# A change to a kernel

A Trainium2 kernel in raw Bass. Each change is traced through the code before it is run; then its result is given, and at the end why.

## The inputs

From the reference program:

~~~python
kernel_name = 'mk_sandwich_d1_jaxref_r4_f09347'
_drawn_inputs = setup_inputs
def setup_inputs(seed: int=0):
    np.random.seed(seed)
    _w = jnp.asarray
    def _L0_attn_setup():
        import jax, jax.numpy as jnp
        import numpy as np
        B, L, D, H = (4, 1024, 512, 16)
        HD = D // H
        EPS = 1e-09
        def phi(x):
            return jax.nn.elu(x) + 1.0
        key = jax.random.key(seed)
        k1, k2, k3 = jax.random.split(key, 3)
        x = jax.random.normal(k1, (B, L, D), dtype=jnp.float32)
        W_qkv = jax.random.normal(k2, (3 * D, D), dtype=jnp.float32) * D ** (-0.5)
        W_out = jax.random.normal(k3, (D, D), dtype=jnp.float32) * D ** (-0.5)
        return {'x': x, 'W_qkv': W_qkv, 'W_out': W_out}
    _L0_attn_in = _L0_attn_setup()
    def _L0_ffn_setup():
        import jax, jax.numpy as jnp
        import numpy as np
        GROUP_SIZE = 64
        def ternary_quant(w_fp32, g=GROUP_SIZE):
            w = w_fp32.astype(jnp.bfloat16)
            w_g = w.reshape(-1, g)
            scale = jnp.clip(jnp.mean(jnp.abs(w_g), axis=-1, keepdims=True), 1e-08, None)
            q = jnp.clip(jnp.round(w_g / scale), -1, 1)
            w_hat = (q * scale).reshape(w.shape)
            return w + jax.lax.stop_gradient(w_hat - w)
        def rms_norm(x):
            eps = jnp.finfo(x.dtype).eps.astype(jnp.float32)
            xf = x.astype(jnp.float32)
            inv = jax.lax.rsqrt(jnp.mean(xf * xf, axis=-1, keepdims=True) + eps)
            return (xf * inv).astype(x.dtype)
        key = jax.random.key(seed)
        k1, k2, k3 = jax.random.split(key, 3)
        B, S, D = (2, 512, 512)
        H = 4 * D
        x = jax.random.normal(k1, (B, S, D), dtype=jnp.float32).astype(jnp.bfloat16)
        w_gate_up = jax.random.normal(k2, (2 * H, D), dtype=jnp.float32) * 0.02
        w_proj = jax.random.normal(k3, (D, H), dtype=jnp.float32) * 0.02
        return {'x': x, 'w_gate_up': w_gate_up, 'w_proj': w_proj}
    _L0_ffn_in = _L0_ffn_setup()
    _d = {'L0_attn_x': _L0_attn_in['x'], 'L0_attn_W_qkv': _L0_attn_in['W_qkv'], 'L0_attn_W_out': _L0_attn_in['W_out'], 'L0_ffn_w_gate_up': _L0_ffn_in['w_gate_up'], 'L0_ffn_w_proj': _L0_ffn_in['w_proj']}
    _x0 = _d['L0_attn_x']
    _d['L0_attn_x'] = jax.random.normal(jax.random.fold_in(jax.random.key(seed), 1), (4, 1024, 512), dtype=_x0.dtype)
    del _x0
    return _d
def setup_inputs(seed=0):
    import zlib
    import numpy as np
    out = dict(_drawn_inputs(seed))
    spreads = {}
    factors = {}
    for name, (base, spread) in spreads.items():
        noise = np.random.default_rng([zlib.crc32(name.encode()), seed]).standard_normal(out[name].shape)
        drawn = base * np.exp(spread * noise) if base else spread * noise
        out[name] = jnp.asarray(drawn.astype(out[name].dtype))
    for name, factor in factors.items():
        out[name] = (out[name] * factor).astype(out[name].dtype)
    return out
~~~

## The kernel

This version passes the check below. Parts that the changes do not touch are left out, as marked.

~~~python
from contextlib import ExitStack
import concourse.bass as bass
from concourse import mybir
F32 = mybir.dt.float32
F32R = mybir.dt.float32r
BF16 = mybir.dt.bfloat16
FP16 = mybir.dt.float16
ALU = mybir.AluOpType
ACT = mybir.ActivationFunctionType
AX_X = mybir.AxisListType.X
P = 128
EPS_LN = 1e-5
# ... lines 13 to 21 left out
def sandwich_kernel(nc, x_in, w_qkv, w_out, w_gu, w_proj, out):
    B, L, D = x_in.shape
    FF = w_proj.shape[1]
    KD = D // P
    N = 512
    NT = N // P
    NC = B * L // N
    NG = 3 * KD
    MT = FF // P
# ... lines 31 to 37 stand in the diff
    ctx = ExitStack()
    with ctx:
        base = (nc.sbuf_base + 31) // 32 * 32
        limit = nc.sbuf_usable_end
        place = {"at": base}
        def sb(name, shape, dt, offset=None):
# ... lines 44 to 52 left out
        def sem(name):
            return ctx.enter_context(nc.semaphore(name))
# ... lines 55 to 62 left out
        acc = sb("acc", [P, N], F32)
        acc_b = sb("acc_b", [P, N], F32)
# ... lines 65 to 70 left out
        at_outt = place["at"]
# ... lines 72 to 78 left out
        tk = sb("tk", [P, 2, N], F32)
        tr = sb("tr", [P, 2, N], F32)
        ts = sb("ts", [P, 2, N], F32)
        at_ht = place["at"]
        ht = sb("ht", [P, 2, N], F32)
        at_x3t_b = place["at"]
        x3t_b = sb("x3t_b", [P, 2, KD, N], FP16)
        xnt_b = sb("xnt_b", [P, 2, KD, N], F32R, at_wproj)
# ... lines 87 to 92 stand in the diff
            return set_c if s == 2 else (tq, tk, tr, ts)
        def xnt_of(c):
            return xnt_b if c == 1 else xnt
# ... lines 96 to 106 stand in the diff
        diag = sb("diag", [P, 2, P], BF16)
        row_max = sb("row_max", [P, MT, 2], F32)
        row_bound = sb("row_bound", [P, MT], F32)
        shrink = sb("shrink", [P, MT], F32)
# ... lines 111 to 125 left out
        x3t_last = sb("x3t_last", [P, 2, KD, N], FP16, at_outt)
        raw_a = [sb(f"raw_a{j}", [P, 3, D], F32, at_wproj + 4 * j * 3 * D) for j in range(KD)]
        raw_a.append(sb("raw_out", [P, KD, D], F32, at_wproj + 4 * KD * 3 * D))
        BATCHES = [("gu", 0), ("gu", 1)]
        for i in range(MT // 2):
            BATCHES += [("gu", m) for m in (2 * i + 2, 2 * i + 3) if m < MT] + [("proj", i)]
        NBATCH = len(BATCHES)
# ... lines 133 to 139 stand in the diff
        QW = 2 * N
        QG = QW // GROUP
        RAW = 3
        PARTS = 1
        RING = 6
        raw_q = sb("raw_q", [P, RAW, N], F32)
        gsc = sb("gsc", [P, RING, QG], BF16)
        grs = sb("grs", [P, RING, QG, 2], F32)
# ... lines 148 to 152 left out
        ps = [ctx.enter_context(nc.psum_tensor(f"bank{b}", [P, N], F32)) for b in range(8)]
        setup_done = sem("setup_done")
        raw_a_in = [sem(f"raw_a_in{i}") for i in range(KD + 1)]
        raw_q_in = [sem(f"raw_q_in{i}") for i in range(RAW)]
# ... lines 157 to 175 left out
        q_out = sem("q_out")
# ... lines 177 to 184 left out
        xt_hi, xt_lo = sem("xt_hi"), sem("xt_lo")
# ... lines 186 to 200 left out
        out_done = sem("out_done")
        o_kept = sem("o_kept")
        ln2_x = sem("ln2_x")
# ... lines 204 to 206 left out
        x3t_hi, x3t_lo = sem("x3t_hi"), sem("x3t_lo")
        FF_MAIN, FF_SECOND = ({name: sem(name + which) for name in (
# ... lines 209 to 211 left out
        ss_done = sem("ss_done")
# ... lines 213 to 215 left out
        def at(per_chunk, c, i):
            return per_chunk * c + (i + 1)
# ... lines 218 to 235 left out
        def wait_group_read(eng, c, g):
            j, part = divmod(g, 3)
            if part == 2:
                eng.wait_ge(kv_done, at(KD, c, j))
            else:
                eng.wait_ge(phi_act, at(2 * KD, c, 2 * j + part))
        def weight_tiles(first, last):
            for r in range(first, last):
                bank = ps[4 + r if r < 4 else r % 4]
                if r < NG:
                    j, part = divmod(r, 3)
# ... lines 247 to 274 left out
        def _(sp):
# ... lines 276 to 281 left out
            def load_halves(first, last):
                for n in range(first, last):
                    if n >= RAW:
                        sp.wait_ge(q_wb, n - RAW + 1)
# ... lines 286 to 289 left out
                    sp.dma_start(dst, src).then_inc(raw_q_in[n % RAW], 16)
            for t in range(NT):
                sp.dma_start(xn[:, t], x_ch[0][:, t]).then_inc(x0_in[t], 16)
            for i in range(KD + 1):
                load_raw(i)
            load_halves(0, RAW)
# ... lines 296 to 312 stand in the diff
            sp.dma_start(out_ch[0], xn[:]).then_inc(stored, 16)
            sp.wait_ge(stored, 16)
            sp.dma_start(xn[:], x_ch[3]).then_inc(x_loaded, 16)
# ... lines 316 to 339 left out
        def _(pe):
            def transpose_raw(first, last):
                for r, bank, _, _, _ in weight_tiles(first, last):
# ... lines 343 to 348 left out
                    elif r >= 4:
                        pe.wait_ge(xt_hi, r - 3)
                        pe.wait_ge(xt_lo, r - 3)
# ... lines 352 to 354 left out
            def transpose_x(c, tiles=range(KD), bank=lambda k: ps[k]):
                for k in tiles:
                    for t in range(NT):
                        if k == 0:
                            pe.wait_ge(xn1_ready, at(NT, c, t))
                        last = pe.transpose(bank(k)[:, t * P:(t + 1) * P], xn[:, t, k * P:(k + 1) * P], ident_f[:])
                    last.then_inc(t1_done, 1)
            def transpose_half(b, i):
                kind, m = BATCHES[b]
                turned = ident_b[:]
# ... lines 365 to 372 stand in the diff
                    pe.wait_ge(q_diag, m + 1)
                    turned = diag[:, m % 2]
                for n in range(KD):
                    cols = slice((i * KD + n) * P, (i * KD + n + 1) * P)
                    for part, w in enumerate(PLACES[b]):
                        last = pe.matmul(ps[3][:, n * P:(n + 1) * P], w[:, cols], turned, start=(part == 0), stop=(part == 1))
                last.then_inc(q_t, 1)
            def group(s, g, start=False):
                j, part = divmod(g, 3)
# ... lines 382 to 389 left out
            def transpose_x1(f, wait_bank, tiles=range(KD), first_bank=0):
                for i, k in enumerate(tiles):
                    wait_bank(k)
                    for t in range(NT):
                        if k == 0:
                            pe.wait_ge(xn3_ready, at(NT, f, t))
                        last = pe.transpose(ps[first_bank + i][:, t * P:(t + 1) * P], xn[:, t, k * P:(k + 1) * P], ident_f[:])
                    last.then_inc(t3_done, 1)
            def gate_up_unit(bank, x, m, which):
                first_row = which * FF + m * P
                for n in range(2 * KD):
                    part, k = divmod(n, KD)
# ... lines 402 to 404 left out
            def gate_up(f, m, single=MT, x=x3t):
                q, c = ffn(f)
                for which in range(2):
                    if m == 0 and which == 0:
                        pe.wait_ge(x3t_hi, KD * (f + 1))
                        pe.wait_ge(x3t_lo, KD * (f + 1))
# ... lines 411 to 415 left out
            def unit(f, m, which):
# ... lines 417 to 421 left out
                if m == 0 and which == 0:
                    pe.wait_ge(x3t_hi, KD * (f + 1))
                    pe.wait_ge(x3t_lo, KD * (f + 1))
                if f == 0:
                    pe.wait_ge(q_out, 2 * GU_AT[m] + 1 + which)
# ... lines 427 to 438 left out
            def project(f, k, att=True):
                q, c = ffn(f)
                wait_hid(f, k)
                if f == 0:
                    pe.wait_ge(q_out, 2 * (PROJ_AT[k // 2] + 1))
                for t in range(NT):
                    if k == 0 and f == 0:
                        pe.wait_ge(x3t_hi, at(KD, 1, t))
                        pe.wait_ge(x3t_lo, at(KD, 1, t))
# ... lines 448 to 452 left out
                last.then_inc(q["pr_done"], 1)
            def project_second(k):
# ... lines 455 to 457 left out
                last.then_inc(FF_SECOND["pr_done"], 1)
            def square_sums(f):
# ... lines 460 to 463 left out
                last.then_inc(ss_done, 1)
            def square_sums_of_step(s, do):
                if do.next:
                    pe.wait_ge(xt_hi, KD * (s + 2))
                    pe.wait_ge(xt_lo, KD * (s + 2))
                elif do.early:
                    pe.wait_ge(x3t_hi, KD * (s + 1))
                    pe.wait_ge(x3t_lo, KD * (s + 1))
                square_sums(s - 1)
            def project_att(s, t, bank=None):
# ... lines 474 to 480 left out
                last.then_inc(out_done, 1)
            def close(s, do):
# ... lines 483 to 492 left out
                for t in range(NT):
                    if do.next:
                        pe.wait_ge(xt_hi, at(KD, s + 1, t))
                        pe.wait_ge(xt_lo, at(KD, s + 1, t))
# ... lines 497 to 501 left out
            def step(s, do):
                f = s - 1
                q, c = ffn(f)
                if do.att:
                    for g in range(AHEAD if s == 3 else 0, NG):
                        if g == 0:
                            pe.wait_ge(xt_hi, KD * (s + 1))
                            pe.wait_ge(xt_lo, KD * (s + 1))
                        if g < 4:
                            pe.wait_ge(fin_x, at(NT, s - 2, g))
                        elif g < 8:
                            pe.wait_ge(ln2_x, at(NT, s - 1, g - 4))
# ... lines 514 to 518 left out
                for m in range(MT):
# ... lines 520 to 535 left out
                    if do.early and m == E_T3 + 1:
                        pe.wait_ge(x3t_hi, KD * s + 2)
                        transpose_x1(s, lambda k: pe.wait_ge(x3t_lo, at(KD, s, k - 2)), (2, 3), 2)
# ... lines 539 to 551 left out
            def attention_of_first():
# ... lines 553 to 555 left out
                pe.wait_ge(xt_hi, KD)
                pe.wait_ge(xt_lo, KD)
# ... lines 558 to 574 left out
            def attention_of_second():
                pe.wait_ge(xt_hi, 2 * KD)
                pe.wait_ge(xt_lo, 2 * KD)
                for g in range(NG):
# ... lines 579 to 581 left out
                        wait_group_read(pe, 1, g - 4)
                    group(1, g, start=True)
                    if g == 6:
                        pe.wait_ge(att_hi, KD)
# ... lines 586 to 603 stand in the diff
                            wait_group_read(pe, 1, 8 + t)
                            project_att(1, t, ps[4 + t])
                pe.wait_ge(ln2_x, 2 * NT)
# ... lines 607 to 613 stand in the diff
                    if last > first:
                        transpose_half(first, 1)
                    unit(1, m - BEHIND, 0)
                    transpose_half(last, int(last == first))
# ... lines 618 to 640 stand in the diff
                pe.wait_ge(xt_lo, 3 * KD)
                for g in range(3):
                    pe.wait_ge(fin_x, at(NT, 0, g))
                    group(2, g, start=True)
# ... lines 645 to 665 left out
                pe.wait_ge(xt_hi, 4 * KD)
                pe.wait_ge(xt_lo, 4 * KD)
# ... lines 668 to 683 left out
        def _(act):
# ... lines 685 to 688 left out
            def cast(b):
                wb = PLACES[b][0]
                if b >= RING:
                    act.wait_ge(q_t, 2 * (b - RING + 1))
                elif b < 4:
                    act.wait_ge(qkv_done, NG)
                else:
                    act.wait_ge(out_done, NT)
                for i in range(2):
                    n = 2 * b + i
                    act.wait_ge(raw_q_in[n % RAW], 16 * (n // RAW + 1))
                    act.activation(wb[:, i * N:(i + 1) * N], raw_q[:, n % RAW], ACT.Copy).then_inc(q_wb, 1)
            def put_half(b, i):
# ... lines 702 to 704 left out
                if kind == "gu":
                    act.activation(half_place(b, i), src, ACT.Copy).then_inc(q_out, 1)
                else:
# ... lines 708 to 710 left out
                    act.activation(half_place(b, i), src, ACT.Copy,
                                   scale=grow[:, 2 * n + i:2 * n + i + 1]).then_inc(q_out, 1)
            def turn(b):
                kind, m = BATCHES[b]
                if kind == "gu":
                    act.wait_ge(q_shrink, m // 2 + 1)
                    if m >= 2:
                        act.wait_ge(q_t, 2 * (GU_AT[m - 2] + 1))
                    act.activation(diag[:, m % 2], unit_b[:], ACT.Copy, scale=shrink[:, m:m + 1]).then_inc(q_diag, 1)
            def turn_and_cast(b):
                if b + 2 < NBATCH:
                    turn(b + 2)
                if b + RING < NBATCH:
                    cast(b + RING)
            def split_x(c, tiles=range(KD), bank=lambda k: ps[k]):
                for k in tiles:
                    act.wait_ge(t1_done, at(KD, c, k))
                    act.activation(xnt_of(c)[:, 0, k], bank(k)[:], ACT.Copy).then_inc(xt_hi, 1)
            def features(s, j, start=False):
                tq, tk, tr, ts = sets_of(s)
                for part, (te, trl) in enumerate(((tq, tr), (tk, ts))):
                    g = 3 * j + part
                    act.wait_ge(qkv_done, at(NG, s, g))
                    if part == 0 and s == 2 and j == 0:
                        act.wait_ge(FF_MAIN["up_done"], MT)
                        act.wait_ge(FF_SECOND["up_done"], MT)
                    if part == 0 and s == 3 and j == 0:
                        act.wait_ge(out_done, 3 * NT)
# ... lines 739 to 742 left out
            def out_hi(s, j):
                act.wait_ge(att_out, at(KD, s, j))
                if s == 2:
                    act.wait_ge(FF_SECOND["pr_done"], j + 1)
                if j == 0 and s == 3:
                    act.wait_ge(FF_SECOND["pr_done"], MT)
                if j == 0 and s > 3:
                    act.wait_ge(out_done, NT * s)
                act.activation(outt_of(s, 0)[:, j], sets_of(s)[2][:, j % 2], ACT.Copy).then_inc(att_hi, 1)
            def x3_hi(f, tiles=range(KD), first_bank=0, x=x3t):
                for i, k in enumerate(tiles):
                    act.wait_ge(t3_done, at(KD, f, k))
                    act.activation(x[:, 0, k], ps[first_bank + i][:], ACT.Copy).then_inc(x3t_hi, 1)
            def hidden_gate(s, m, single=MT):
# ... lines 757 to 765 left out
                if f == 1 and m == 0:
                    act.wait_ge(out_done, 2 * NT)
                act.activation(ht_of(f)[:, m % 2], pair_bank(f, m, 0, single)[:], ACT.Silu,
                               scale=1.0 / SCALE3).then_inc(q["silu_done"], 1)
            def hidden_hi(s, m):
                f = s - 1
                q, c = ffn(f)
                act.wait_ge(q["h_done"], at(MT, c, m))
                if f == 1:
                    if m == 0:
                        act.wait_ge(att_lo, 2 * KD)
# ... lines 777 to 791 stand in the diff
                f = s - 1
                q, c = ffn(f)
                h = ht_of(f)[:, m % 2]
                act.wait_ge(q["h_lo"], at(MT, c, m))
                if m == 0 and f > 1:
                    act.wait_ge(ss_done, f)
                act.activation(acc_of(f)[:] if m == 0 else h, h, ACT.Square, scale=grow[:, m:m + 1]).then_inc(q["sq_done"], 1)
# ... lines 799 to 802 left out
            def close(s, do):
                if do.next:
                    act.wait_ge(qkv_done, NG * (s + 1))
                    for k in range(KD):
                        act.wait_ge(t1_done, at(KD, s + 1, k))
                        act.activation(xnt[:, 0, k], ps[k][:], ACT.Copy).then_inc(xt_hi, 1)
            def step(s, do):
# ... lines 810 to 813 left out
                for m in range(MT):
                    hidden(s, m, do.single)
                    if do.early and E_OUT <= m < E_OUT + NT:
                        t = m - E_OUT
                        act.wait_ge(out_done, at(NT, s, t))
                        act.activation(o_last[:, t], ps[2 + t % 2][:], ACT.Copy).then_inc(o_kept, 1)
# ... lines 820 to 822 left out
                    if m in (3, 5) and do.att:
                        out_hi(s, 1 + m // 2)
                close(s, do)
            def start():
                split_weights(0, 4)
                split_x(0)
                split_weights(4, 4 * KD)
                features(0, 0, True), features(0, 1, True), split_x(1)
                out_hi(0, 0), features(0, 2, True), out_hi(0, 1), features(0, 3, True)
# ... lines 832 to 845 stand in the diff
                    hidden_gate(1, m), put_half(first, 0)
                    if n > 0:
                        hidden_square(2, n - 1)
                    hidden_hi(1, m)
                    if last > first:
                        put_half(first, 1)
                    hidden_gate(2, n), put_half(last, int(last == first)), hidden_square(1, m), hidden_hi(2, n)
                    if last > first:
# ... lines 854 to 862 stand in the diff
                act.wait_ge(qkv_done, 3 * NG)
                split_x(3, bank=lambda k: ps[4 + k])
            start()
            run_steps(act, step)
        @block.gpsimd
        def _(pool):
            for n, (t, v) in enumerate(((ident_f, 0.0), (ident_b, 0.0), (unit_b, 0.0), (ones, 1.0), (mhalf, -0.5), (grs, GROUP * 1e-8))):
# ... lines 870 to 874 left out
            def part(a, i):
# ... lines 876 to 879 left out
            def divide(b):
                wb, yq = PLACES[b]
                pool.wait_ge(q_rec, b + 1)
                for i in range(PARTS):
                    pool.tensor_tensor(part(yq, i), part(wb, i), spread(grs[:, b % RING, :, 0], i), ALU.mult).then_inc(q_y, 1)
            def row_power(i):
# ... lines 886 to 893 left out
            def scale_back(b):
                yq = PLACES[b][1]
                pool.wait_ge(q_tern, b + 1)
                for i in range(PARTS):
                    pool.tensor_tensor(part(yq, i), part(yq, i), spread(gsc[:, b % RING], i), ALU.mult).then_inc(q_wh, 1)
            def rstd(which, c):
                q = LN[which]
                pool.wait_ge(q["var_s"], 2 * (c + 1))
                pool.tensor_tensor(q["rstd"][:], q["var"][:], mhalf[:].to_broadcast([P, NT]), ALU.pow).then_inc(q["rstd_s"], 1)
                pool.wait_ge(q["rstd_s"], c + 1)
                pool.tensor_tensor(q["nb"][:], q["nm"][:], q["rstd"][:], ALU.mult).then_inc(q["nb_s"], 1)
                pool.wait_ge(q["nb_s"], c + 1)
                own_instruction(pool)
# ... lines 907 to 911 left out
            def numden(s, j):
# ... lines 913 to 927 left out
            def power_and_divide(b):
                divide(b)
                if BATCHES[b][0] == "gu" and BATCHES[b][1] % 2 == 1:
                    row_power(BATCHES[b][1] // 2)
# ... lines 932 to 934 left out
            def finish_x1_rows(f, x1=x1):
                for t in range(NT):
                    pool.wait_ge(ln2_x, at(NT, f, t))
                    own_instruction(pool)
                    pool.tensor_scalar(x1[:, t], x1[:, t], 1.0, LN["2"]["nb"][:, t:t + 1], ALU.mult, ALU.add).then_inc(x1_ready, 1)
            def norm_x1(s, x1=x1, early=False):
# ... lines 941 to 955 left out
            def add_square(f, m):
                q, c = ffn(f)
                acc = acc_of(f)
                if m >= 1:
                    pool.wait_ge(q["sq_done"], at(MT, c, m))
                    if m > 1:
                        pool.wait_ge(q["acc_done"], (MT - 1) * c + m - 1)
                    pool.tensor_tensor(acc[:], acc[:], ht_of(f)[:, m % 2], ALU.add).then_inc(q["acc_done"], 1)
# ... lines 964 to 981 left out
            def step(s, do):
                if do.att:
                    finish_x1(s - 1), numden(s, 0), norm_x1(s), numden(s, 1), numden(s, 2), numden(s, 3)
                for m in range(MT):
                    add_square(s - 1, m)
# ... lines 987 to 989 left out
                        finish_x1(s, x1_last)
                    if do.early and m == E_NORM:
                        norm_x1(s + 1, x1=x1_last, early=True)
# ... lines 993 to 1011 stand in the diff
                    if TURNED[m][-1] > b:
                        scale_back_and_divide(b + 1)
                    if n > 0:
                        add_square(1, n - 1)
                    if m == MT - 1:
# ... lines 1017 to 1023 stand in the diff
                numden(2, 0), numden(2, 1), norm_x(3), numden(2, 2), numden(2, 3)
                close(2, Step(2))
            start()
            run_steps(pool, step)
        @block.vector
        def _(dve):
            def split_weights(first, last):
                for r, bank, hi, lo, cols in weight_tiles(first, last):
# ... lines 1032 to 1034 left out
            def scale(b):
                if b < NBATCH:
                    scale_sums(b), scale_rest(b)
# ... lines 1038 to 1042 left out
            def scale_rest(b):
# ... lines 1044 to 1047 left out
                dve.tensor_reduce(scales, grs[:, b % RING], AX_X, ALU.max).then_inc(q_scale, 1)
                dve.wait_ge(q_scale, b + 1)
                dve.reciprocal(grs[:, b % RING, :, 0], scales).then_inc(q_rec, 1)
# ... lines 1051 to 1056 left out
            def row_shrink(i):
                pair = slice(2 * i, 2 * i + 2)
                dve.wait_ge(q_grow, i + 1)
                dve.reciprocal(shrink[:, pair], grow[:, pair]).then_inc(q_shrink, 1)
            def shrink_turned(b):
                if b < NBATCH and BATCHES[b][0] == "gu" and BATCHES[b][1] % 2 == 1:
                    row_shrink(BATCHES[b][1] // 2)
            def ternary(b):
                if b >= NBATCH:
                    return
                y = PLACES[b][1][:]
                dve.wait_ge(q_y, PARTS * (b + 1))
                dve.tensor_scalar(y, y, 1.0 / GROUP, -1.0 / GROUP, ALU.min, ALU.max).then_inc(q_clip, 1)
                dve.wait_ge(q_clip, b + 1)
                dve.tensor_scalar(y, y, ROUND, ROUND, ALU.add, ALU.subtract).then_inc(q_tern, 1)
            def diff(b):
                if b >= NBATCH:
                    return
                wb, yq = PLACES[b]
                dve.wait_ge(q_wh, PARTS * (b + 1))
                dve.tensor_tensor(yq[:], yq[:], wb[:], ALU.subtract).then_inc(q_diff, 1)
            def stats(which, c, src, wait):
# ... lines 1079 to 1091 left out
                else:
                    eps = EPS_LN * (D // HEADS) if which == "2" else EPS_LN
                    scale = SCALE3 ** -2 if which == "3" else 1.0
                    dve.tensor_scalar(q["var"][:], q["mv"][:, :, 1], eps, scale, ALU.add, ALU.mult).then_inc(q["var_s"], 1)
# ... lines 1096 to 1106 left out
            def front_features(s, j):
                tq, tk, tr, ts = sets_of(s)
                d = j % 2
                dve.wait_ge(phi_act, at(2 * KD, s, 2 * j))
                dve.scalar_tensor_tensor(tq[:, d], tq[:, d], 1.0, tr[:, d], ALU.min, ALU.add).then_inc(phiq, 1)
                dve.wait_ge(phi_act, at(2 * KD, s, 2 * j + 1))
                dve.scalar_tensor_tensor(tk[:, d], tk[:, d], 1.0, ts[:, d], ALU.min, ALU.add).then_inc(phik, 1)
            def front_products(s, j, start=False):
                tq, tk, tr, ts = sets_of(s)
                d = j % 2
                dve.wait_ge(qkv_done, at(NG, s, 3 * j + 2))
                dve.wait_ge(phiq, at(KD, s, j))
                dve.wait_ge(phik, at(KD, s, j))
                dve.tensor_tensor(tr[:, d], tk[:, d], qkv_bank(start, 3 * j + 2)[:], ALU.mult).then_inc(kv_done, 1)
            def front_sums(s, j, odd):
# ... lines 1122 to 1133 left out
                dve.tensor_copy(carry[:, 1, j:j + 1], ts[:, d, N - 1:N]).then_inc(carry_done, 1)
                dve.wait_ge(kvc_done, at(KD, s, j))
                dve.tensor_copy(carry[:, 0, j:j + 1], tr[:, d, N - 1:N]).then_inc(carry_done, 1)
            def back_reciprocal(s, j):
                tq, tk, tr, ts = sets_of(s)
                d = j % 2
                dve.wait_ge(den_ready, at(KD, s, j))
                dve.reciprocal(tk[:, d], tk[:, d]).then_inc(rec_done, 1)
            def back_output(s, j):
                tq, tk, tr, ts = sets_of(s)
                d = j % 2
                dve.wait_ge(num_ready, at(KD, s, j))
                dve.wait_ge(rec_done, at(KD, s, j))
                dve.wait_ge(carry_done, 2 * KD * s + 2 * (j + 1))
                dve.tensor_tensor(tr[:, d], tq[:, d], tk[:, d], ALU.mult).then_inc(att_out, 1)
            def back_lo(s, j):
                tq, tk, tr, ts = sets_of(s)
                d = j % 2
                dve.wait_ge(att_hi, at(KD, s, j))
                if s == 2:
                    dve.wait_ge(FF_SECOND["pr_done"], KD + j + 1)
                dve.tensor_tensor(outt_of(s, 1)[:, j], tr[:, d], outt_of(s, 0).bitcast(F32)[:, j], ALU.subtract).then_inc(att_lo, 1)
            def back_split(s, j):
                back_output(s, j)
                back_lo(s, j)
            def stats_att(s, first_bank=0):
                stats("2", s, lambda t: ps[first_bank + t][:], lambda t: dve.wait_ge(out_done, at(NT, s, t)))
            def add_ln2(f, x1=x1, o=lambda t: ps[t][:]):
                dve.wait_ge(xres_loaded, 16 * (f + 1))
                dve.wait_ge(LN["2"]["rstd_s"], f + 1)
                for t in range(NT):
                    dve.scalar_tensor_tensor(x1[:, t], o(t), LN["2"]["rstd"][:, t:t + 1], x1[:, t],
                                             ALU.mult, ALU.add).then_inc(ln2_x, 1)
            def stats_x1(f, x1=x1):
                stats("3", f, lambda t: x1[:, t], lambda t: dve.wait_ge(x1_ready, at(NT, f, t)))
            def x3_lo(f, tiles=range(KD), first_bank=0, x=x3t):
                for i, k in enumerate(tiles):
                    dve.wait_ge(x3t_hi, at(KD, f, k))
                    dve.tensor_tensor(x[:, 1, k], ps[first_bank + i][:], x[:, 0, k], ALU.subtract).then_inc(x3t_lo, 1)
# ... lines 1173 to 1175 left out
            def hidden_value(f, m, single=MT):
                q, c = ffn(f)
                h = ht_of(f)[:, m % 2]
                dve.wait_ge(q["silu_done"], at(MT, c, m))
                dve.wait_ge(q["up_done"], at(MT, c, m))
                dve.tensor_tensor(h, h, pair_bank(f, m, 1, single)[:], ALU.mult).then_inc(q["h_done"], 1)
            def hidden_lo(f, m):
                q, c = ffn(f)
                dve.wait_ge(q["h_hi"], at(MT, c, m))
                dve.tensor_tensor(hid_of(f, 1, m), ht_of(f)[:, m % 2], hid_of(f, 0, m), ALU.subtract).then_inc(q["h_lo"], 1)
            def split_x(c, tiles=range(KD), bank=lambda k: ps[k]):
                x = xnt_of(c)
                for k in tiles:
                    dve.wait_ge(xt_hi, at(KD, c, k))
                    dve.tensor_tensor(x[:, 1, k], bank(k)[:], x[:].bitcast(F32)[:, 0, k], ALU.subtract).then_inc(xt_lo, 1)
            def read_square_sums(f):
                dve.wait_ge(ss_done, f + 1)
# ... lines 1193 to 1199 left out
            def close(s, do):
# ... lines 1201 to 1204 left out
                def before_tile(t):
# ... lines 1206 to 1209 left out
                    elif t == 0:
                        dve.wait_ge(q["pr_done"], MT * (c + 1))
# ... lines 1212 to 1243 left out
            def tile(s, j):
                d = (s, j + 1) if j < KD - 1 else (s + 1, 0)
                back_reciprocal(s, j)
                front_features(*d), front_products(*d, True)
                back_output(s, j)
                front_sums(*d, d[0] % 2 == 1)
                back_lo(s, j)
            def start():
                stats_x(0)
                split_weights(0, 4)
                split_x(0)
# ... lines 1255 to 1280 stand in the diff
                    shrink_turned(b + 3), scale(b + 4), hidden_value(1, n)
                    if TURNED[m][-1] > b:
                        diff(b + 2)
                    hidden_lo(1, n)
                    if TURNED[m][-1] > b:
                        ternary(b + 3), shrink_turned(b + 4), scale(b + 5)
                    if m == MT - 2:
                        stats_x(2)
                def before_first(t):
                    if t == 0:
                        dve.wait_ge(FF_MAIN["pr_done"], MT)
# ... lines 1292 to 1304 stand in the diff
                back_reciprocal(2, 3), back_output(2, 3), back_lo(2, 3)
                split_x(3, bank=lambda k: ps[4 + k])
                stats("f", 1, lambda t: ps[t][:], before_second)
                dve.wait_ge(back_x1, 16)
# ... lines 1309 to 1332 left out
~~~

## The check

Each version is built for the chip and then run in the instruction-level simulator with its race detector on. The run must end, and the outputs must be finite and agree with the reference within bounds. A version can fail by a data race, a semaphore race, a deadlock, NaN or inf, wrong values, a read of memory that it has not written, or a refusal by the build. The simulator fills memory that was never written with NaN and refuses most reads of bytes that still belong to an earlier tile. The race detector takes semaphore waits and drains, with what follows from them, as order. Queue order serves between TensorE's matmuls and transposes, except in the row-tile case below; on another engine it does not order a compute instruction's write after an earlier compute instruction's read, whatever the distance. It also counts as data races, when nothing orders them, two engines on one PSUM bank and 32-partition quadrant, reads included; two matmuls from different row tiles of one tiling mode into one bank and quadrant; and two Pool instructions in which different Q7 cores both read or both write the same 16 partitions, the cores being counted from each operand's start partition. A wait on an engine's compute instruction covers its earlier compute instructions. Most reads of SBUF or PSUM bytes last written under another tensor's name are refused, padding included.

## Change 1, to the kernel above

~~~diff
--- before.py
+++ after.py
@@ -31,7 +31,8 @@
     HR = KD
     LAG = 3
     AHEAD = 3
-    BEHIND = 4
+    BEHIND = 6
+    EARLY = 3
     assert L == 2 * N and KD == 4 and NT == 4 and MT == 16
     x_ch = x_in.rearrange("b l d -> (b l) d").rearrange("(c t p) d -> c p t d", t=NT, p=P)
     out_ch = out.rearrange("b l d -> (b l) d").rearrange("(c t p) d -> c p t d", t=NT, p=P)
@@ -87,6 +88,8 @@
         outt_b = sb("outt_b", [P, 2, KD, N], F32R, at_wproj + 2 * MT * D)
         x1_b = sb("x1_b", [P, NT, D], F32, at_sets + 4 * NT * D)
         hid_b = [sb(f"hid_b{m}", [P, 2, N], FP16, (at_sets if m < MT // 2 else at_outt) + 4 * N * (m % (MT // 2))) for m in range(MT)]
+        hid_early = [sb(f"hid_early{m}", [P, 2, N], FP16, at_outt + 4 * N * m) for m in range(EARLY)]
+        acc_early = sb("acc_early", [P, N], F32, at_outt + 4 * N * EARLY)
         outt_c = sb("outt_c", [P, 2, KD, N], F32R, at_sets)
         set_c = [sb(f"set_c{i}", [P, 2, N], F32, (at_x3t, at_x3t_b)[i // 2] + 8 * N * (i % 2)) for i in range(4)]
         def sets_of(s):
@@ -96,11 +99,13 @@
         def outt_of(c, part):
             return {1: outt_b, 2: outt_c}.get(c, outt)[:, part]
         def hid_of(f, part, m):
+            if f == 0 and m < EARLY:
+                return hid_early[m][:, part]
             return hid_b[m][:, part] if f == 1 else hid[:, part, m % HR]
         def ht_of(f):
             return ht_b if f == 1 else ht
         def acc_of(f):
-            return acc_b if f == 1 else acc
+            return {0: acc_early, 1: acc_b}.get(f, acc)
         ident_f = sb("ident_f", [P, P], F32)
         ident_b = sb("ident_b", [P, P], BF16)
         unit_b = sb("unit_b", [P, P], BF16)
@@ -133,7 +138,7 @@
         GU_AT = {m: BATCHES.index(("gu", m)) for m in range(MT)}
         PROJ_AT = {i: BATCHES.index(("proj", i)) for i in range(MT // 2)}
         TURNED = {0: [2], 1: [3], 2: [4], 3: [5]}
-        for m in range(BEHIND, MT):
+        for m in range(4, MT):
             n = TURNED[m - 1][-1] + 1
             TURNED[m] = [n, n + 1] if m % 2 == 0 else [n]
         assert TURNED[MT - 1] == [NBATCH - 1]
@@ -296,17 +301,17 @@
             sp.wait_ge(t1_done, KD)
             sp.dma_start(xn[:], x_ch[1]).then_inc(x_loaded, 16)
             sp.dma_start(x1[:], x_ch[0]).then_inc(xres_loaded, 16)
-            load_halves(RAW, 15)
+            load_halves(RAW, 20)
             sp.wait_ge(att_hi, 2 * KD)
             sp.wait_ge(att_lo, 2 * KD)
             sp.dma_start(x1_b[:], x_ch[1]).then_inc(xres_loaded, 16)
-            load_halves(15, 22)
+            load_halves(20, 26)
             sp.wait_ge(x1_ready, 2 * NT)
             sp.dma_start(out_ch[1], x1_b[:]).then_inc(kept_x1, 16)
-            load_halves(22, 26)
+            load_halves(26, 30)
             sp.wait_ge(t3_done, 2 * KD)
             sp.dma_start(xn[:], x_ch[2]).then_inc(x_loaded, 16)
-            load_halves(26, 2 * NBATCH)
+            load_halves(30, 2 * NBATCH)
             sp.wait_ge(y_ready, NT)
             sp.wait_ge(kept_x1, 16)
             sp.dma_start(x1[:], out_ch[1]).then_inc(back_x1, 16)
@@ -365,8 +370,7 @@
                 if i == 0:
                     pe.wait_ge(q_diff, b + 1)
                 if b == 0 and i == 0:
-                    pe.wait_ge(x3t_hi, KD)
-                    pe.wait_ge(x3t_lo, KD)
+                    pe.wait_ge(ln2_x, NT)
                 else:
                     pe.wait_ge(q_out, 2 * b + i)
                 if kind == "gu" and i == 1:
@@ -586,18 +590,21 @@
                         pe.wait_ge(att_lo, KD)
                         for t in range(NT):
                             project_att(0, t)
-                pe.wait_ge(ln2_x, NT)
-                transpose_x1(0, lambda k: None)
             def feed_forward_of_both():
-                for b in (0, 1):
-                    for i in range(2):
-                        transpose_half(b, i)
+                def wait_first_batch(k):
+                    if k == KD - 1:
+                        pe.wait_ge(q_out, 2)
+                transpose_half(0, 0), transpose_half(0, 1)
+                transpose_x1(0, wait_first_batch)
                 for m in range(BEHIND):
+                    first, last = TURNED[m][0], TURNED[m][-1]
                     unit(0, m, 0)
-                    transpose_half(TURNED[m][0], 0)
+                    transpose_half(first if m > 0 else 1, 0)
                     unit(0, m, 1)
-                    transpose_half(TURNED[m][0], 1)
-                    if m == 0:
+                    transpose_half(first if m > 0 else 1, 1)
+                    if m == 0 or last > first:
+                        transpose_half(last, 0), transpose_half(last, 1)
+                    if m == EARLY - 1:
                         pe.wait_ge(att_hi, 2 * KD)
                         pe.wait_ge(att_lo, 2 * KD)
                         for t in range(NT):
@@ -607,7 +614,8 @@
                 transpose_x1(1, lambda k: None, first_bank=4)
                 for m in range(BEHIND, MT):
                     first, last = TURNED[m][0], TURNED[m][-1]
-                    project(0, m - BEHIND)
+                    for k in range(EARLY) if m == BEHIND else (m - 4,):
+                        project(0, k)
                     unit(0, m, 0)
                     transpose_half(first, 0)
                     unit(0, m, 1)
@@ -618,23 +626,24 @@
                     unit(1, m - BEHIND, 1)
                     if last > first:
                         transpose_half(last, 1)
-                for m in range(MT, MT + BEHIND):
-                    k = m - MT
-                    unit(1, m - BEHIND, 0)
-                    if k < 2:
-                        project(0, MT - BEHIND + 2 * k), project(0, MT - BEHIND + 2 * k + 1)
-                    if k == 0:
+                for i in range(BEHIND):
+                    n = MT - BEHIND + i
+                    unit(1, n, 0)
+                    if i < 2:
+                        project(0, MT - 4 + 2 * i), project(0, MT - 3 + 2 * i)
+                    if i == 0:
                         pe.wait_ge(q_out, 2 * NBATCH)
-                    else:
-                        pe.wait_ge(xt_hi, at(KD, 2, k - 1))
-                        pe.wait_ge(xt_lo, at(KD, 2, k - 1))
-                    if k == 2:
+                    elif i < KD:
+                        pe.wait_ge(xt_hi, at(KD, 2, i - 1))
+                        pe.wait_ge(xt_lo, at(KD, 2, i - 1))
+                    if i == 2:
                         pe.wait_ge(ss_read, 1)
-                    transpose_x(2, (k,), lambda k: ps[3])
-                    unit(1, m - BEHIND, 1)
-                    if k == 1:
-                        pe.wait_ge(xt_hi, at(KD, 2, k))
-                        pe.wait_ge(xt_lo, at(KD, 2, k))
+                    if i < KD:
+                        transpose_x(2, (i,), lambda k: ps[3])
+                    unit(1, n, 1)
+                    if i == 1:
+                        pe.wait_ge(xt_hi, at(KD, 2, i))
+                        pe.wait_ge(xt_lo, at(KD, 2, i))
                         square_sums(0)
             def attention_of_third():
                 pe.wait_ge(xt_hi, 3 * KD)
@@ -777,15 +786,19 @@
                     if m == MT // 4:
                         act.wait_ge(kept_x1, 16)
                     if m == MT // 2:
-                        act.wait_ge(out_done, NT)
+                        act.wait_ge(FF_MAIN["pr_done"], EARLY)
+                    if m == MT // 2 + EARLY:
+                        act.wait_ge(ss_done, 1)
                     if m == 3 * MT // 4:
                         act.wait_ge(q_t, 2 * NBATCH)
                 else:
                     if f == 0 and m == 0:
+                        act.wait_ge(out_done, NT)
+                    if f == 0 and m == EARLY:
                         act.wait_ge(out_done, 2 * NT)
                     if m == 0:
                         act.wait_ge(q["pr_done"], MT * c)
-                    if m >= HR:
+                    if m >= (HR + EARLY if f == 0 else HR):
                         act.wait_ge(q["pr_done"], at(MT, c, m - HR))
                 act.activation(hid_of(f, 0, m), ht_of(f)[:, m % 2], ACT.Copy).then_inc(q["h_hi"], 1)
             def hidden_square(s, m):
@@ -832,14 +845,20 @@
                 cast(0), cast(1), out_hi(0, 2), features(1, 0, True)
                 cast(2), out_hi(0, 3), features(1, 1, True)
                 cast(3), out_hi(1, 0), features(1, 2, True)
-                cast(4), out_hi(1, 1), features(1, 3, True)
-                cast(5), turn(0), turn(1), out_hi(1, 2), x3_hi(0)
-                put_half(0, 0), put_half(0, 1), turn_and_cast(0), out_hi(1, 3)
-                put_half(1, 0), put_half(1, 1), turn_and_cast(1)
-                for m in range(BEHIND):
-                    b = TURNED[m][0]
-                    hidden_gate(1, m), put_half(b, 0), hidden_hi(1, m), put_half(b, 1)
-                    turn_and_cast(b), hidden_square(1, m)
+                cast(4), turn(0), turn(1), put_half(0, 0), put_half(0, 1), cast(5)
+                x3_hi(0), out_hi(1, 1), hidden_gate(1, 0), features(1, 3, True)
+                put_half(1, 0), hidden_hi(1, 0), put_half(1, 1), turn(2), turn(3), cast(6), cast(7)
+                put_half(2, 0), put_half(2, 1), cast(8), hidden_square(1, 0), out_hi(1, 2)
+                for m in range(1, BEHIND):
+                    hidden_gate(1, m)
+                    for n, b in enumerate(TURNED[m]):
+                        put_half(b, 0)
+                        if n == 0:
+                            hidden_hi(1, m)
+                        put_half(b, 1), cast(b + RING)
+                    hidden_square(1, m), turn(TURNED[m][-1] + 1)
+                    if m == 1:
+                        out_hi(1, 3)
                 x3_hi(1, first_bank=4, x=x3t_b)
                 for m in range(BEHIND, MT):
                     first, last, n = TURNED[m][0], TURNED[m][-1], m - BEHIND
@@ -854,9 +873,12 @@
                         put_half(last, 1)
                     for b in TURNED[m]:
                         turn_and_cast(b)
-                for m in range(MT, MT + BEHIND):
-                    n = m - BEHIND
-                    hidden_gate(2, n), hidden_square(2, n - 1), split_x(2, (m - MT,), lambda k: ps[3]), hidden_hi(2, n)
+                for i in range(BEHIND):
+                    n = MT - BEHIND + i
+                    hidden_gate(2, n), hidden_square(2, n - 1)
+                    if i < KD:
+                        split_x(2, (i,), lambda k: ps[3])
+                    hidden_hi(2, n)
                 hidden_square(2, MT - 1)
                 features(2, 0, True), features(2, 1, True), out_hi(2, 0), features(2, 2, True)
                 out_hi(2, 1), features(2, 3, True), out_hi(2, 2), out_hi(2, 3)
@@ -993,19 +1015,22 @@
                 close(s, do)
             def start():
                 norm_x(0), numden(0, 0), norm_x(1), numden(0, 1), numden(0, 2), numden(0, 3)
-                numden(1, 0), divide(0), numden(1, 1), rstd("2", 0), finish_x1_rows(0)
-                divide(1), row_power(0), scale_back(0), norm_x1(1), numden(1, 2), divide(2), scale_back(1)
-                numden(1, 3), divide(3), row_power(1), scale_back(2), divide(4), scale_back(3), divide(5)
+                numden(1, 0), divide(0), scale_back(0), numden(1, 1), divide(1), row_power(0)
+                rstd("2", 0), finish_x1_rows(0), norm_x1(1), scale_back(1), divide(2)
+                numden(1, 2), scale_back(2), divide(3), row_power(1)
                 for m in range(BEHIND):
-                    b = TURNED[m][0]
-                    scale_back(b + 2)
+                    if m == BEHIND - 1:
+                        norm_x1(2, x1_b)
+                    for b in TURNED[m]:
+                        scale_back(b + 1), power_and_divide(b + 2)
+                    add_square(0, m)
                     if m == 0:
+                        numden(1, 3)
+                    if m == BEHIND - 3:
                         rstd("2", 1)
-                    if m == 1:
+                    if m == BEHIND - 2:
                         finish_x1_rows(1, x1_b)
-                    if m == 2:
-                        norm_x1(2, x1_b)
-                    power_and_divide(b + 4), add_square(0, m)
+                scale_back(TURNED[BEHIND][0] + 1), power_and_divide(TURNED[BEHIND][0] + 2), power_and_divide(TURNED[BEHIND][0] + 3)
                 for m in range(BEHIND, MT):
                     b, n = TURNED[m][0], m - BEHIND
                     scale_back_and_divide(b), add_square(0, m)
@@ -1017,7 +1042,7 @@
                         norm_x(2)
                 for m in range(MT - BEHIND, MT):
                     add_square(1, m - 1)
-                    if m == MT - 3:
+                    if m == MT - BEHIND + 1:
                         rstd("f", 0)
                 add_square(1, MT - 1)
                 close(1, Step(1))
@@ -1255,26 +1280,34 @@
                 split_weights(4, 4 * KD)
                 front(0, 0, False, True), stats_x(1)
                 tile(0, 0), split_x(1), tile(0, 1), tile(0, 2), tile(0, 3)
-                scale(0), tile(1, 0), scale(1)
+                scale(0), tile(1, 0), ternary(0), scale(1)
                 stats_att(0)
-                back_reciprocal(1, 1), front_features(1, 2), front_products(1, 2, True), ternary(0)
-                back_output(1, 1), front_sums(1, 2, True)
-                add_ln2(0), back_lo(1, 1), row_shrink(0)
-                stats_x1(0)
-                scale(2), tile(1, 2), ternary(1), diff(0), scale(3)
-                back_reciprocal(1, 3), x3_lo(0), back_output(1, 3), row_shrink(1), ternary(2), back_lo(1, 3)
-                diff(1), scale(4), ternary(3), diff(2), scale(5)
-                for m in range(BEHIND):
+                back_reciprocal(1, 1), row_shrink(0)
+                add_ln2(0), stats_x1(0)
+                diff(0), ternary(1), scale(2)
+                front_features(1, 2), front_products(1, 2, True), x3_lo(0), diff(1)
+                back_output(1, 1), front_sums(1, 2, True), back_lo(1, 1), scale(3), ternary(2)
+                diff(2), hidden_value(0, 0), back_reciprocal(1, 2), row_shrink(1), ternary(3), hidden_lo(0, 0), scale(4)
+                front_features(1, 3), front_products(1, 3, True), back_output(1, 2), front_sums(1, 3, True), back_lo(1, 2)
+                for m in range(1, BEHIND):
                     b = TURNED[m][0]
-                    hidden_value(0, m), diff(b + 1), hidden_lo(0, m), ternary(b + 2)
-                    if m == 0:
+                    if m == BEHIND - 1:
+                        stats_x1(1, x1_b)
+                    shrink_turned(b + 1), diff(b), ternary(b + 1), hidden_value(0, m)
+                    if m == 1:
+                        back_reciprocal(1, 3)
+                    if TURNED[m][-1] > b:
+                        scale(b + 2), diff(b + 1), ternary(b + 2)
+                    hidden_lo(0, m), scale(TURNED[m][-1] + 2)
+                    if m == 1:
+                        back_split(1, 3)
+                    if m == BEHIND - 3:
                         stats_att(1, 4)
-                    if m == 1:
+                    if m == BEHIND - 2:
                         add_ln2(1, x1_b, lambda t: ps[4 + t][:])
-                    if m == 2:
-                        stats_x1(1, x1_b)
-                    shrink_turned(b + 3), scale(b + 4)
+                b = TURNED[BEHIND][0]
                 x3_lo(1, first_bank=4, x=x3t_b)
+                diff(b), ternary(b + 1), scale(b + 2), scale(b + 3)
                 for m in range(BEHIND, MT):
                     n, b = m - BEHIND, TURNED[m][0]
                     hidden_value(0, m), diff(b + 1), hidden_lo(0, m), ternary(b + 2)
@@ -1292,13 +1325,16 @@
                 def before_second(t):
                     if t == 0:
                         dve.wait_ge(FF_SECOND["pr_done"], MT)
-                for m in range(MT, MT + BEHIND):
-                    n = m - BEHIND
-                    hidden_value(1, n), split_x(2, (m - MT,), lambda k: ps[3]), hidden_lo(1, n)
-                    if m == MT + 1:
+                for i in range(BEHIND):
+                    n = MT - BEHIND + i
+                    hidden_value(1, n)
+                    if i < KD:
+                        split_x(2, (i,), lambda k: ps[3])
+                    hidden_lo(1, n)
+                    if i == 1:
                         read_square_sums(0)
                         stats("f", 0, lambda t: ps[4 + t][:], before_first)
-                    if m == MT + 2:
+                    if i == 2:
                         add_final(0)
                 front_features(2, 0), read_square_sums(1), front_products(2, 0, True), front_sums(2, 0, False)
                 tile(2, 0), stats_x(3), tile(2, 1), tile(2, 2)
~~~

### Trace

1. Hunks in order.
 - Constants: BEHIND 4→6, EARLY = 3.
 - SBUF: hid_early[0..2] and acc_early laid at at_outt; no growth.
 - hid_of and acc_of: f == 0 uses the new views.
 - TURNED: built from m = 4 whatever BEHIND is.
 - SP: load_halves cut at 20, 26, 30 (was 15, 22, 26), around the att, x1_ready and t3_done waits.
 - transpose_half: batch 0 waits ln2_x; bank 3.
 - PE: x1 transposes moved after batch 0; loops to 6; project_att(1) at m == 2; project(0, 0..2) at m == 6; tail of 6.
 - ACT hidden_hi: waits on out_done, pr_done and ss_done.
 - ACT start and tail: casts, turns, put_halves, out_hi reordered.
 - Pool start: rstd("2", 1) at m == 3, finish_x1_rows(1) at m == 4, norm_x1(2) at m == 5; rstd("f", 0) at MT - 5.
 - DVE start and tail: the matching reorder.

2. Views. Each hid_early is 2·512·2 = 2048 bytes, at offsets 0, 2048 and 4096; acc_early takes 6144..8191. hid_b[8..10] lie over hid_early and hid_b[11] over acc_early. Who clears outt of chunk 0? `if f == 0 and m == 0: act.wait_ge(out_done, NT)` in hidden_hi precedes the first write of hid_early[0] and the later first write of acc_early, both on ACT. project_att(0) follows the att_lo wait on PE, so out_done NT also covers the writes of outt. Writes to hid_early come before its reads, under that name. Closed by that wait.

3. Reuse by hid_b. m = 8 waits `FF_MAIN["pr_done"], EARLY`, which covers the project reads of hid_early 0..2. m = 11 waits `ss_done, 1`. At i = 1 the tail has n = 11. PE runs unit(1, 11, 1), waits xt_hi and xt_lo at 2·4+2 = 10, and then square_sums(0). ACT's split_x(2, (1,)) gives xt_hi 10 before hidden_hi(2, 11), and DVE's split_x gives xt_lo 10 before hidden_lo(1, 11). There is no cycle in that corner.

4. The ring hid for f == 0 starts at m = 3, with slots m % 4. m = 3..6 need no pr_done; m = 7 waits pr_done at(16, 0, 3) = 4, that is project(0, 3). On PE, m = 6 runs project 0..2 and m = 7 runs project(0, 3) before unit(0, 7, 0). The m = 3 write waits out_done 8, from project_att(1) at m == 2. ACT reaches that after out_hi(1, 3) at m = 1, and DVE after back_split(1, 3) at m = 1. These close.

5. Bank 3 at the front. transpose_half(0, 0) waits ln2_x 4, so add_ln2(0) has finished with banks 0..3. transpose_x1 waits q_out 2 before k = 3 writes ps[3]. transpose_half(1, 0) then follows unit(0, 0, 0), which waits x3t_hi and x3t_lo at 4, so bank 3 is free again. Closed. The banks of unit itself are among left-out lines; nothing is claimed of them.

6. TURNED by hand: 0:[2], 1:[3], 2:[4], 3:[5], 4:[6, 7], 5:[8], 6:[9, 10], ..., 15:[23]. NBATCH = 24, so the assertion holds. The early loops now reach m = 4, whose two batches the old four-trip loop did not include.

7. Loads against casts. cast(b) reads halves 2b and 2b+1, and waits `raw_q_in[n % RAW], 16 * (n // RAW + 1)`. Front: cast(8) needs halves 16 and 17; m = 1 does cast(9), halves 18 and 19. These lie in load_halves(RAW, 20). Half 19 needs q_wb 17, the first half of cast(8). Then SP waits att_hi and att_lo 8; ACT does out_hi(1, 3) at the end of m = 1 and DVE back_lo at m = 1. m = 2 does cast(10), halves 20 and 21, and m = 3 cast(11), halves 22 and 23: all in load_halves(20, 26). This much runs.

8. m = 4 on ACT: hidden_gate(1, 4), put_half(6, 0), hidden_hi(1, 4), put_half(6, 1), cast(12), put_half(7, 0), put_half(7, 1), cast(13), and only then `hidden_square(1, m)`. cast(12) takes halves 24 and 25, loaded before the cut. cast(13) begins with half 26: slot 26 % 3 = 2, value 16·(8+1) = 144. Loads into slot 2 are n = 2, 5, 8, ..., 23, 26, so the ninth is load 26 itself. Who issues load 26? SP, after `load_halves(20, 26)`, `sp.wait_ge(x1_ready, 2 * NT)` and the store of x1_b. So cast(13) cannot start until x1_ready reaches 8.

9. Who raises x1_ready to 8? finish_x1_rows(0) gives 4. The other four come from `if m == BEHIND - 2: finish_x1_rows(1, x1_b)`, that is m = 4 on Pool. What stands before it in that trip? scale_back(7), power_and_divide(8), scale_back(8), power_and_divide(9), then `add_square(0, m)`. For m = 4 that does `pool.wait_ge(q["sq_done"], at(MT, c, m))` = 5, with c = 0. The fifth sq_done is the increment of hidden_square(1, 4) on ACT, the instruction behind cast(13).

10. Correcting the range of step 7: the cut at 26 is not far enough for the m = 4 trip. The loop is: ACT cast(13) waits load 26; SP waits x1_ready 8; Pool waits sq_done 5 before finish_x1_rows(1); sq_done 5 is queued on ACT behind cast(13). Can another increment break it? sq_done comes only from hidden_square, one per m, and trips 0..3 give 4. The other printed hidden_square calls of f = 0 come later. On x1_ready, finish_x1 of later chunks stands after this point on Pool. On raw_q_in[2], a further increment needs SP. No exit.

11. Does Pool reach add_square(0, 4)? power_and_divide(9) needs q_rec 10 from DVE scale(9), at the end of DVE's m = 4 after hidden_lo(0, 4). hidden_lo needs only h_hi 5, given on ACT before its casts. scale(9) rests on cast(9). Whether Pool stops there or in add_square, it does not pass sq_done 5, so the hang does not depend on timing. The old code avoided it: finish_x1_rows(1) stood at m = 1, and half 22 was first needed by cast(11) at the end of m = 3.

12. Remaining places, briefly. The SP cut at 30 before t3_done 8 serves cast(14) in m = 5 (halves 28 and 29), but it is never reached. The PE tail transposes x(2) only for i < 4, matching split_x on ACT and DVE.

13. Weighing: the view reuse and bank 3 are ordered by printed waits. The four-link cycle of ACT, SP and Pool at m = 4 is certain on every schedule and leaves the run stuck before any store of the second half. The forecast is a deadlock.

Verdict before the run: it deadlocks (chance of passing: 4 in 100).

### Result

The version deadlocked.

~~~text
DeadlockException: Deadlock detected!
simulate(): machine quiescent with 12 timeline(s) still parked — deadlock:
  Core 0: PL waits for ACT, ACT waits for SP, SP waits for PL.
  Core 0: PL is stuck at I-8632 (EventSemaphore, just before kernel.py:985): sq_done (Sem190) is 4 and must be >= 5. ACT I-6961 (Activation, kernel.py:811) would add 1, but comes 2 instructions after I-6957, where ACT is stuck; 107 more instructions would add to it.
  Core 0: ACT is stuck at I-6957 (Activation, kernel.py:709): raw_q_in2 (Sem124) is 128 and must be >= 144. SP I-213 (DMACopy, kernel.py:295) would add 16, but comes 1 instruction after I-211, where SP is stuck; 7 more instructions would add to it.
  Core 0: SP is stuck at I-211 (DMACopy, kernel.py:310): x1_ready (Sem179) is 4 and must be >= 8. PL I-8636 (TensorScalarPtr, kernel.py:961) would add 1, but comes 3 instructions afte
~~~

## Trying a fix

Step 10 found this loop. ACT's raw_q_in2 at 128 of 144 is load 26, wanted by cast(13); SP's x1_ready at 4 of 8 stands before that load; Pool's sq_done at 4 of 5 is its wait in add_square(0, 4). Halves 26 and 27 belong before the x1_ready wait.

~~~diff
--- before.py
+++ after.py
@@ -306,8 +306,8 @@
             sp.wait_ge(att_lo, 2 * KD)
             sp.dma_start(x1_b[:], x_ch[1]).then_inc(xres_loaded, 16)
-            load_halves(20, 26)
+            load_halves(20, 28)
             sp.wait_ge(x1_ready, 2 * NT)
             sp.dma_start(out_ch[1], x1_b[:]).then_inc(kept_x1, 16)
-            load_halves(26, 30)
+            load_halves(28, 30)
             sp.wait_ge(t3_done, 2 * KD)
             sp.dma_start(xn[:], x_ch[2]).then_inc(x_loaded, 16)
~~~

Load 27 needs q_wb 25, the first half of cast(12), so cast(13) gets both halves and hidden_square(1, 4) gives sq_done 5. Pool then raises x1_ready to 8. Cast(14) takes halves 28 and 29, still before the t3_done wait. No buffer or count changes. The risk is a race or a wait in the six-trip loops or tail that the deadlock hid, some of it on left-out lines. Chance of passing: 72 in 100.

The patched version passed the check.

The run confirms that the cut at 28 ends the deadlock and that no race or second hang was hidden behind it; the patched version was not run on a chip. It cures the fault. The change stays whole. The store of x1_b now queues behind load 27, which waits for q_wb 25. That costs the store no freedom: its x1_ready 8 comes only after sq_done 5, and so after cast(13) has consumed load 27. No other printed cut needs mending.

## Why change 1 failed

The rule is that a load must be issued before any wait on its queue whose count can be reached only after that load has been consumed. It comes from the in-order queues: each of ACT, SP and Pool stops at a count that only another stopped queue can raise. Before the change the four early trips ended at cast(11), and `finish_x1_rows(1, x1_b)` stood in trip 1.

By the code's waits a chip would hang as well. The Trainium skill's page "Debugging Trainium Hangs" lists an unsatisfiable set of waits among the usual causes of a hang.

The trace in hindsight. The forecast of a deadlock was right. Steps 8 to 10 decided it. The "four-link cycle" of step 13 counts the four clauses of step 10, the last of them queue order on ACT; the message gives three engines and three waits. The result settles the doubt of step 11: Pool does reach `add_square(0, 4)` and stops there. The orders found closed in steps 2 to 5 rest on printed waits and agree with the patched version, which keeps those lines and passed; step 5 left the banks of `unit` open because its lines are left out. The cut at 30 that step 12 looked at did serve cast(14) once the loop was gone.

To carry over. When a software-pipelined loop gains trips before a fixed cut in a DMA queue, find the instruction that brings the count of the cut's wait to its value, compute the last load index that must be consumed before that instruction can run, and check that this load is issued before the wait. Here that is load 27; loads 28 and 29, which trip 5 consumes, may stand behind the x1_ready wait.
